# A change to a kernel

A Trainium2 kernel in raw Bass. Each change is traced through the code before it is run; then its result is given, and at the end why.

## The inputs

From the reference program:

~~~python
kernel_name = 'mk_adaln_d1_jaxref_r2_e56152'
_drawn_inputs = setup_inputs
def setup_inputs(seed: int=0):
    np.random.seed(seed)
    _w = jnp.asarray
    def _L0_attn_setup():
        import jax, jax.numpy as jnp
        import numpy as np
        EPS = 1e-12
        key = jax.random.key(seed)
        k1, k2 = jax.random.split(key)
        b, n, d = (4, 2048, 512)
        x = jax.random.normal(k1, (b, n, d), dtype=jnp.float32)
        W_qkva = jax.random.normal(k2, (3 * d, d), dtype=jnp.float32) * 0.02
        gamma = jnp.ones((d,), dtype=jnp.float32)
        return {'x': x, 'W_qkva': W_qkva, 'gamma': gamma}
    _L0_attn_in = _L0_attn_setup()
    def _L0_ffn_setup():
        import jax, jax.numpy as jnp
        import numpy as np
        BLOCK = 16
        _GRID = jnp.array([0.0, 0.5, 1.0, 1.5, 2.0, 3.0, 4.0, 6.0], dtype=jnp.float32)
        _MID = jnp.array([0.25, 0.75, 1.25, 1.75, 2.5, 3.5, 5.0], dtype=jnp.float32)
        def fp4_quant_dequant(x):
            shape = x.shape
            xb = x.reshape(shape[:-1] + (shape[-1] // BLOCK, BLOCK))
            scale = jnp.max(jnp.abs(xb), axis=-1, keepdims=True) / 6.0
            scale = jnp.maximum(scale, jnp.float32(1e-12))
            xn = xb / scale
            idx = jnp.searchsorted(_MID, jnp.abs(xn))
            q = _GRID[idx] * jnp.sign(xn) * scale
            return q.reshape(shape)
        def fp4_linear(x, w):
            xq = fp4_quant_dequant(x)
            wq = fp4_quant_dequant(w)
            return jnp.einsum('bsk,nk->bsn', xq, wq)
        key = jax.random.key(seed)
        k1, k2, k3, k4 = jax.random.split(key, 4)
        H, I = (512, 1408)
        x = jax.random.normal(k1, (4, 2048, H), dtype=jnp.float32)
        w_gate = jax.random.normal(k2, (I, H), dtype=jnp.float32) * 0.02
        w_up = jax.random.normal(k3, (I, H), dtype=jnp.float32) * 0.02
        w_down = jax.random.normal(k4, (H, I), dtype=jnp.float32) * 0.02
        return {'x': x, 'w_gate': w_gate, 'w_up': w_up, 'w_down': w_down}
    _L0_ffn_in = _L0_ffn_setup()
    _L0_c = _w((lambda *s: np.random.randn(*s).astype(np.float32) * 0.05)(2, 512))
    _L0_wmod = _w((lambda *s: np.random.randn(*s).astype(np.float32) * 0.05)(512, 6 * 512) * 512 ** (-0.5))
    _d = {'L0_attn_x': _L0_attn_in['x'], 'L0_attn_W_qkva': _L0_attn_in['W_qkva'], 'L0_attn_gamma': _L0_attn_in['gamma'], 'L0_ffn_w_gate': _L0_ffn_in['w_gate'], 'L0_ffn_w_up': _L0_ffn_in['w_up'], 'L0_ffn_w_down': _L0_ffn_in['w_down'], 'L0_c': _L0_c, 'L0_wmod': _L0_wmod}
    _x0 = _d['L0_attn_x']
    _d['L0_attn_x'] = jax.random.normal(jax.random.fold_in(jax.random.key(seed), 1), (2, 4096, 512), dtype=_x0.dtype)
    del _x0
    return _d
def setup_inputs(seed=0):
    import zlib
    import numpy as np
    out = dict(_drawn_inputs(seed))
    spreads = {'L0_attn_gamma': (1.0, 0.6)}
    factors = {'L0_ffn_w_gate': 2.689}
    for name, (base, spread) in spreads.items():
        noise = np.random.default_rng([zlib.crc32(name.encode()), seed]).standard_normal(out[name].shape)
        drawn = base * np.exp(spread * noise) if base else spread * noise
        out[name] = jnp.asarray(drawn.astype(out[name].dtype))
    for name, factor in factors.items():
        out[name] = (out[name] * factor).astype(out[name].dtype)
    return out
~~~

## The kernel

This version passes the check below. Parts that the changes do not touch are left out, as marked.

~~~python
from contextlib import ExitStack
import concourse.bass as bass
from concourse import mybir
ALU = mybir.AluOpType
ACT = mybir.ActivationFunctionType
AX = mybir.AxisListType
F32 = mybir.dt.float32
F16 = mybir.dt.float16
I32 = mybir.dt.int32
P = 128
LN_EPS = 1e-5
NORM_EPS = 1e-12
# ... lines 13 to 21 left out
def adaln_block_kernel(nc, x, w_qkva, gamma, w_gate, w_up, w_down, c, w_mod, out):
    B, S, D = x.shape
    F = w_gate.shape[0]
    KD = D // P
    KF = F // P
# ... lines 27 to 29 left out
    NT = S // P
    CH = D // P
    NQ = 3 * CH
    CHUNKS = [(s, min(GT, F - s)) for s in range(0, F, GT)]
    NC = len(CHUNKS)
    NBX, NBF = D // BLOCK, F // BLOCK
    assert D == GT and F % P == 0 and NC == 3 and NG % 2 == 0 and NT % 2 == 0
    x1_dram = nc.dram_tensor("x1_scratch", (B, S, D), F32, kind="Internal").ap()
    x_group = x.rearrange("b (g j p) d -> (b g) p j d", p=P, j=NJ)
    x1_group = x1_dram.rearrange("b (g j p) d -> (b g) p j d", p=P, j=NJ)
    x1_tile = x1_dram.rearrange("b (t p) d -> (b t) p d", p=P)
    out_tile = out.rearrange("b (t p) d -> (b t) p d", p=P)
    with ExitStack() as ctx:
        def sb(name, shape, dt=F32):
            return ctx.enter_context(nc.sbuf_tensor(name, shape, dt))
        def sem(name):
            return ctx.enter_context(nc.semaphore(name))
        wq_hi, wq_lo = (sb(f"wq_{h}", [P, KD, 3 * D], F16) for h in ("hi", "lo"))
        wgu_hi, wgu_lo = (sb(f"wgu_{h}", [P, KD, 2 * F], F16) for h in ("hi", "lo"))
        wd_hi, wd_lo = (sb(f"wd_{h}", [P, KF, D], F16) for h in ("hi", "lo"))
        one_ca, sa, one_cb, sbb, gb = (sb(n, [P, B, D]) for n in ("one_ca", "sa", "one_cb", "sbb", "gb"))
        ident = sb("ident", [P, P])
# ... lines 52 to 60 left out
        def col(name, n=1):
            if name not in cols:
                cols[name] = (sum(k for _, k in cols.values()), n)
            at, n = cols[name]
            assert at + n <= 64
            return small[:, at:at + n]
# ... lines 67 to 72 left out
        bank = [ctx.enter_context(nc.psum_tensor(f"bank{n}", [P, 512], F32)) for n in range(8)]
        LEAD = 3
        def wait(eng, s, value):
            if not (isinstance(value, int) and value <= 0):
                eng.wait_ge(s, value)
        def groups(eng, body):
            for b in range(B):
                for g in range(LEAD):
                    body(b * NG + g, g % 2, b, g == 0, False)
                with eng.Fori(b * NG + LEAD, b * NG + NG - 1, 2) as i:
                    body(i, 1, b, False, False)
                    body(i + 1, 0, b, False, False)
                body(b * NG + NG - 1, 1, b, False, True)
        def tiles(eng, body):
# ... lines 87 to 99 stand in the diff
        ga_size = view(CH * B).rearrange("p (c b) -> p c b", b=B)
        c_loaded, wmod_loaded, wq_loaded = sem("c_loaded"), sem("wmod_loaded"), sem("wq_loaded")
        ident_zero, ident_ready = sem("ident_zero"), sem("ident_ready")
        silu_ready, c_wide_ready = sem("silu_ready"), sem("c_wide_ready")
        mod_ready, mod_copied = sem("mod_ready"), sem("mod_copied")
        vec_turned = sem("vec_turned")
# ... lines 106 to 109 left out
        ROWS = [(part, dst, add) for part, dst, add in
                ((1, one_ca, 1.0), (0, sa, 0.0), (4, one_cb, 1.0), (3, sbb, 0.0), (5, gb, 0.0))]
        MOD = [(b, *row) for row in ROWS for b in range(B)]
        NMOD = len(MOD)
        with nc.Block() as block:
            @block.sync
            def _(sp):
                sp.dma_start(vec_rows[0:B * KD, :], c.rearrange("b (k p) -> (b k) p", p=P)).then_inc(c_loaded, 16)
                sp.dma_start(vec_rows[B * KD:NV, :], gamma.rearrange("(k p) -> k p", p=P)).then_inc(c_loaded, 16)
                sp.dma_start(wq_nat, w_qkva.rearrange("(n p) k -> p n k", p=P)).then_inc(wq_loaded, 16)
                sp.dma_start(wmod, w_mod.rearrange("(k p) n -> p k n", p=P)).then_inc(wmod_loaded, 16)
            @block.gpsimd
            def _(pool):
                pool.memset(ident[:, :], 0.0).then_inc(ident_zero, 1)
# ... lines 124 to 127 left out
                pool.affine_select(out=ident[:, :], in_=ident[:, :], compare_op=ALU.not_equal, fill=1.0,
# ... lines 129 to 133 left out
            def _(act):
                act.wait_ge(vec_turned, 1)
                act.activation(silu_c[:, :, :].rearrange("p k b -> p b k"),
                               bank[3][:, 0:B * KD].rearrange("p (b k) -> p b k", b=B), ACT.Silu).then_inc(silu_ready, 1)
                act.wait_ge(silu_ready, 1)
                act.activation(c_wide, silu_c[:, :, :].unsqueeze(3).broadcast_to([P, KD, B, P]),
                               ACT.Copy).then_inc(c_wide_ready, 1)
                act.wait_ge(gamma_scaled, 1)
                for n in range(KD * 3):
                    k, part = n // 3, n % 3
                    act.wait_ge(wq_turned, n + 1)
                    act.activation(wq_hi[:, k, part * D:(part + 1) * D], bank[4 + n % 4][:, :], ACT.Copy,
                                   scale=col("gamma_q", KD)[:, k:k + 1]).then_inc(wq_hi_ready, 1)
            @block.tensor
            def _(pe):
                pe.wait_ge(ident_ready, 1)
                pe.wait_ge(c_loaded, 32)
                pe.transpose(bank[3][:, 0:NV], vec_rows[:, :], ident[0:NV, 0:NV]).then_inc(vec_turned, 1)
                pe.wait_ge(wq_loaded, 16)
                for n in range(KD * 3):
                    k, part = n // 3, n % 3
                    if n >= 4:
                        pe.wait_ge(wq_split, n - 3)
                    for m in range(CH):
                        last = pe.transpose(bank[4 + n % 4][:, m * P:(m + 1) * P],
                                            wq_nat[:, part * CH + m, k * P:(k + 1) * P], ident[:, :])
# ... lines 160 to 170 left out
                for m in range(CH):
                    for k in range(KD):
                        at = 2 * D + m * P
# ... lines 174 to 177 left out
            def _(dve):
                step = [0]
                def then(ins):
                    step[0] += 1
                    ins.then_inc(setup_step, 1)
                    dve.wait_ge(setup_step, step[0])
# ... lines 184 to 202 left out
                for n in range(KD * 3):
                    k, part = n // 3, n % 3
                    at = slice(part * D, (part + 1) * D)
                    dve.wait_ge(wq_hi_ready, n + 1)
                    dve.scalar_tensor_tensor(wq_lo[:, k, at], bank[4 + n % 4][:, :], col("gamma_q", KD)[:, k:k + 1],
                                             wq_hi[:, k, at], ALU.mult, ALU.subtract).then_inc(wq_split, 1)
                for n, (b, part, dst, add) in enumerate(MOD):
                    dve.wait_ge(mod_ready, n + 1)
                    dve.tensor_scalar(dst[:, b, :], bank[n % 3][:, :], add, None, ALU.add).then_inc(mod_copied, 1)
# ... lines 212 to 245 left out
        for n, (w, at, width) in enumerate(PIECES):
            if w < 2:
                t0, nt = at // D, width // D
                for k in range(KD):
                    dst = [half[:, k, w * F + t0 * P:w * F + (t0 + nt) * P] for half in (wgu_hi, wgu_lo)]
                    TURNS.append((n, dst, [at + t * D + k * P for t in range(nt)]))
            else:
                m = at // F
                for k0 in range(0, KF, 4):
                    nk = min(4, KF - k0)
                    dst = [half[:, k0:k0 + nk, m * P:(m + 1) * P] for half in (wd_hi, wd_lo)]
# ... lines 257 to 270 left out
        with nc.Block() as block:
# ... lines 272 to 296 left out
            def _(act):
                def hi(t):
                    act.wait_ge(w_turned, t + 1)
                    act.activation(TURNS[t][1][0], turn_out(t), ACT.Copy).then_inc(w_hi_ready, 1)
# ... lines 301 to 323 left out
            def _(dve):
# ... lines 325 to 329 left out
                step = [0]
                def then(ins):
                    step[0] += 1
                    ins.then_inc(wk_step, 1)
                    dve.wait_ge(wk_step, step[0])
# ... lines 335 to 350 left out
                for n, (w, at, width) in enumerate(PIECES):
# ... lines 352 to 357 left out
                    dve.tensor_reduce(s, blocks, AX.X, ALU.max, apply_absolute_value=True).then_inc(wamax_ready, 1)
# ... lines 359 to 410 left out
        with nc.Block() as block:
            @block.sync
            def _(sp):
                def load_x(i, p):
                    wait(sp, xhat_ready, NJ * (i - 1))
                    sp.dma_start(xs[p], x_group[i]).then_inc(xs_loaded[p], 16)
                load_x(0, 0)
                load_x(1, 1)
                def group(i, p, b, first, last):
                    if not (b == B - 1 and last):
                        if not (b == B - 1 and isinstance(i, int) and i + 2 >= NGA):
                            sp.wait_ge(xhat_ready, NJ * (i + 1))
                            sp.dma_start(xs[p], x_group[i + 2]).then_inc(xs_loaded[p], 16)
                    if not (b == 0 and first):
                        sp.wait_ge(x1_ready, NJ * i)
                        sp.dma_start(x1_group[i - 1], xr[1 - p]).then_inc(x1_stored[1 - p], 16)
                    if not (b == 0 and first):
                        wait(sp, x1_stored[p], 8 * (i - p))
                    sp.dma_start(xr[p], x_group[i]).then_inc(xr_loaded[p], 16)
# ... lines 430 to 438 left out
                sp.wait_ge(x1_ready, NJ * NGA)
                sp.dma_start(x1_group[NGA - 1], xr[1]).then_inc(x1_stored[1], 16)
                for p in range(2):
                    sp.wait_ge(x1_stored[p], 8 * NGA)
            @block.gpsimd
            def _(pool):
                def adaln(i, p, b):
                    pool.wait_ge(mv_ready, NJ * (i + 1))
                    pool.tensor_tensor(rstd[:, p, :], mv[:, p, :, 1], ln_eps[:, 0:NJ], ALU.add).then_inc(var_ready, 1)
                    pool.wait_ge(var_ready, i + 1)
                    pool.tensor_tensor(rstd[:, p, :], rstd[:, p, :], minus_half[:, 0:NJ], ALU.pow).then_inc(rstd_ready, 1)
                    pool.wait_ge(rstd_ready, i + 1)
                    pool.tensor_tensor(shift[:, p, :], mv[:, p, :, 0], rstd[:, p, :], ALU.mult).then_inc(mr_ready, 1)
                    pool.wait_ge(mr_ready, i + 1)
                    pool.tensor_tensor(shift[:, p, :], shift[:, p, :], minus_one[:, 0:NJ], ALU.mult).then_inc(shift_ready, 1)
                    for j in range(NJ):
                        pool.wait_ge(xhat_ready, NJ * i + j + 1)
                        pool.tensor_tensor(u[p][:, j, :], u[p][:, j, :], one_ca[:, b, :], ALU.mult).then_inc(ca_ready, 1)
                        pool.wait_ge(ca_ready, NJ * i + j + 1)
                        pool.tensor_tensor(u[p][:, j, :], u[p][:, j, :], sa[:, b, :], ALU.add).then_inc(h_ready, 1)
                    pool.wait_ge(ssq_ready, NJ * (i + 1))
                    pool.tensor_tensor(spare[:, 0:1], spare[:, 1:2], spare[:, 2:3], ALU.mult)
                    pool.tensor_scalar(rnorm[:, p, :], ssq[:, p, :], NORM_EPS ** 2, None, ALU.max).then_inc(ssq_kept, 1)
                    pool.wait_ge(ssq_kept, i + 1)
                    pool.tensor_tensor(rnorm[:, p, :], rnorm[:, p, :], minus_half[:, 0:NJ], ALU.pow).then_inc(pow_ready, 1)
                    pool.wait_ge(pow_ready, i + 1)
                    pool.tensor_tensor(spare[:, 0:1], spare[:, 1:2], spare[:, 2:3], ALU.mult)
                    pool.tensor_scalar(rnorm[:, p, :], rnorm[:, p, :], float(D) ** 0.5 * 2.0 ** U_BITS, None,
                                       ALU.mult).then_inc(rnorm_ready, 1)
# ... lines 468 to 473 left out
            def _(act):
                def apply(i, p):
                    act.wait_ge(shift_ready, i + 1)
                    wait(act, xs_loaded[p], 8 * (i - p) + 16)
                    wait(act, uT_turned, KD * (i - 1))
                    for j in range(NJ):
                        act.activation(u[p][:, j, :], xs[p][:, j, :], ACT.Identity, scale=rstd[:, p, j:j + 1],
                                       bias=shift[:, p, j:j + 1]).then_inc(xhat_ready, 1)
                def squares(i, p):
                    for j in range(NJ):
                        act.wait_ge(h_ready, NJ * i + j + 1)
                        wait(act, ssq_ready, NJ * i + j)
# ... lines 486 to 492 left out
                def hi(i, p):
                    for k in range(KD):
                        act.wait_ge(uT_turned, KD * i + k + 1)
                        if k == 0:
                            wait(act, q_ready, CH * (i - 1))
                        act.activation(uT_hi[p][:, k, :], t_bank[k % 2][:, :], ACT.Copy).then_inc(uT_hi_ready, 1)
                def decays(i, m):
                    act.wait_ge(a_ready, CH * i + m + 1)
                    wait(act, state_ready, CH * i + m - 1)
# ... lines 502 to 507 left out
                def group(i, p, b, first, last):
                    more = not (b == B - 1 and last)
# ... lines 510 to 523 left out
            def _(pe):
                def turn_u(i, p):
                    pe.wait_ge(u_ready, NJ * (i + 1))
                    for k in range(KD):
                        if k < 2:
                            wait(pe, x1_ready, NJ * (i - 2) + 3 + k)
                            wait(pe, uT_ready, KD * i - 1 + k)
# ... lines 531 to 536 left out
                def products(i, p, m):
                    if m == 0:
                        pe.wait_ge(uT_ready, KD * (i + 1))
                    wait(pe, mix_ready, CH * i + m - 1)
                    for part, dst, ready in ((2, a_bank, a_ready), (1, kv_bank, kv_ready), (0, q_bank, q_ready)):
                        at = slice(part * D + m * P, part * D + (m + 1) * P)
# ... lines 543 to 548 left out
                        last.then_inc(ready, 1)
# ... lines 550 to 575 left out
            def _(dve):
                def stats(i, p):
                    wait(dve, xs_loaded[p], 8 * (i - p) + 16)
                    wait(dve, shift_ready, i - 1)
                    for j in range(NJ):
                        dve.bn_stats(bn[:, p, j, :], xs[p][:, j, :]).then_inc(bn_ready, 1)
                def mean_var(i, p):
                    for j in range(NJ):
                        dve.bn_aggr(mv[:, p, j, :], bn[:, p, j, :]).then_inc(mv_ready, 1)
# ... lines 585 to 589 left out
                def mix(i, p, b, m, first):
                    dve.wait_ge(decay_ready, CH * i + m + 1)
                    dve.wait_ge(kv_ready, CH * i + m + 1)
                    dve.tensor_tensor_scan(state[m], decay[m % 2], kv_bank[m % 2][:, :],
                                           0.0 if first else state[m][:, GT - 1:GT],
# ... lines 595 to 597 left out
                    wait(dve, mix_turned, NJ * (i - 1))
                    dve.scalar_tensor_tensor(mixT[p][:, m, :], q_bank[m % 2][:, :], ga[:, m, b:b + 1], state[m],
                                             ALU.mult, ALU.mult).then_inc(mix_ready, 1)
                def add_x(i, p):
                    wait(dve, xr_loaded[p], 8 * (i - p) + 16)
# ... lines 603 to 606 left out
                stats(0, 0)
                dve.wait_ge(bn_ready, NJ)
                mean_var(0, 0)
                stats(1, 1)
                dve.wait_ge(bn_ready, 2 * NJ)
                mean_var(1, 1)
                lo(0, 0)
                def group(i, p, b, first, last, has_second=True):
                    mix(i, p, b, 0, first)
                    mix(i, p, b, 1, first)
                    if not (b == 0 and first):
                        add_x(i - 1, 1 - p)
                    mix(i, p, b, 2, first)
                    if not (b == B - 1 and last):
                        lo(i + 1, 1 - p)
                    if has_second:
                        stats(i + 2, p)
                    mix(i, p, b, 3, first)
                    if has_second:
                        mean_var(i + 2, p)
                for b in range(B):
                    end = b == B - 1
                    for g in range(LEAD):
                        group(b * NG + g, g % 2, b, g == 0, False)
                    with dve.Fori(b * NG + LEAD, b * NG + NG - 3, 2) as i:
# ... lines 632 to 638 left out
        xn_in = [view(D) for _ in range(2)]
        x_res = [view(D) for _ in range(2)]
        xn = [view(D) for _ in range(2)]
# ... lines 642 to 644 left out
        xT_hi = [view(D // 2).bitcast(F16).rearrange("p (k t) -> p k t", k=KD) for _ in range(2)]
        xT_lo = [view(D // 2).bitcast(F16).rearrange("p (k t) -> p k t", k=KD) for _ in range(2)]
        h = [view(F) for _ in range(2)]
        y_h, e_h = view(F), view(F)
        s_h = [view(NBF) for _ in range(2)]
        r_h, sn_h = view(NBF), [view(NBF) for _ in range(2)]
        hT_hi = [view(F // 2).bitcast(F16).rearrange("p (k t) -> p k t", k=KF) for _ in range(2)]
        hT_lo = [view(F // 2).bitcast(F16).rearrange("p (k t) -> p k t", k=KF) for _ in range(2)]
        gated = [view(D) for _ in range(2)]
        fst = sb("fst", [P, 2, 16])
        BN, MEAN, VAR, RSTD, MR, SMAX, TWO_P, PH, DSC, HK = (slice(0, 6), slice(6, 7), slice(7, 8), slice(8, 9),
# ... lines 656 to 662 stand in the diff
        r_loaded = [sem(f"r_loaded{p}") for p in range(2)]
        o_stored = [sem(f"o_stored{p}") for p in range(2)]
        names = ("fbn fmv fvar frstd fmr fshift fxhat fcb fh xamax xs_ xr_ xz xy xe xt xn_ xsn xq xturn xhi xlo "
                 "gate up silu hid hamax hs hr hsmax htwo hp hz hy he ht hn hk hsn hq dsc hturn hhi hlo down gat fout")
        F_ = {n: sem("f_" + n) for n in names.split()}
        with nc.Block() as block:
            @block.sync
# ... lines 670 to 699 stand in the diff
                    pool.wait_ge(F_["fvar"], i + 1)
                    pool.tensor_tensor(st[:, RSTD], st[:, RSTD], minus_half[:, 0:1], ALU.pow).then_inc(F_["frstd"], 1)
                    pool.wait_ge(F_["frstd"], i + 1)
# ... lines 703 to 708 stand in the diff
                    pool.tensor_tensor(xn[p], xn[p], sbb[:, b, :], ALU.add).then_inc(F_["fh"], 1)
                def xq(i, p, b):
                    pool.wait_ge(F_["xs_"], i + 1)
                    pool.tensor_tensor(sn_x[p], s_x[p], col("x_minus_k", B)[:, b:b + 1].broadcast_to([P, NBX]),
                                       ALU.mult).then_inc(F_["xsn"], 1)
                    pool.wait_ge(F_["xsn"], i + 1)
                    pool.wait_ge(F_["xn_"], i + 1)
                    pool.tensor_tensor(xn[p].rearrange("p (b k) -> p b k", k=BLOCK),
                                       e_x.rearrange("p (b k) -> p b k", k=BLOCK),
                                       sn_x[p].unsqueeze(2).broadcast_to([P, NBX, BLOCK]), ALU.mult).then_inc(F_["xq"], 1)
                def h_scales(i, p):
                    pool.wait_ge(F_["htwo"], i + 1)
                    wait(pool, F_["hq"], i - 1)
                    pool.tensor_tensor(fst[:, p, HK], fst[:, p, TWO_P], h_minus[:, 0:1], ALU.mult).then_inc(F_["hk"], 1)
                    pool.wait_ge(F_["hk"], i + 1)
                    pool.tensor_tensor(sn_h[p], s_h[p], fst[:, p, HK].broadcast_to([P, NBF]),
                                       ALU.mult).then_inc(F_["hsn"], 1)
                    pool.wait_ge(F_["hp"], i + 1)
                    wait(pool, F_["gat"], i - 1)
                    pool.tensor_tensor(fst[:, p, DSC], fst[:, p, PH], col("down_scale"), ALU.mult).then_inc(F_["dsc"], 1)
                def add_x(i, p):
# ... lines 730 to 744 stand in the diff
                add_x(NTA - 1, 1)
            @block.scalar
            def _(act):
                def apply(i, p):
                    act.wait_ge(F_["fshift"], i + 1)
                    wait(act, f_loaded[p], 8 * (i - p) + 16)
                    wait(act, F_["xturn"], i - 1)
                    act.activation(xn[p], xn_in[p], ACT.Identity, scale=fst[:, p, RSTD],
                                   bias=fst[:, p, MR]).then_inc(F_["fxhat"], 1)
                def y_of_x(i, p):
                    act.wait_ge(F_["xz"], i + 1)
                    wait(act, F_["xn_"], i)
                    act.activation(y_x, xn[p], ACT.Copy, scale=2.0 ** -22).then_inc(F_["xy"], 1)
# ... lines 758 to 764 stand in the diff
                    q = (p * NC + n) % 2
                    act.wait_ge(F_["gate"], NC * i + n + 1)
                    if n == 0:
                        wait(act, F_["hturn"], len(HT) * (i - 1))
                    act.activation(h[p][:, at:at + w], g_bank[q][:, 0:w], ACT.Silu,
                                   scale=col("gate_scale", B)[:, b:b + 1]).then_inc(F_["silu"], 1)
                def h_hi(i, p, n):
# ... lines 772 to 801 stand in the diff
            @block.tensor
            def _(pe):
# ... lines 804 to 839 stand in the diff
                    m = 0
                    for n, (k0, nk) in enumerate(HT):
# ... lines 842 to 864 stand in the diff
                def stats(i, p):
                    st = fst[:, p, :]
                    wait(dve, f_loaded[p], 8 * (i - p) + 16)
                    wait(dve, F_["fxhat"], i - 1)
                    dve.bn_stats(st[:, BN], xn_in[p]).then_inc(F_["fbn"], 1)
                def mean_var(i, p):
# ... lines 871 to 901 stand in the diff
                    q = (p * NC + n) % 2
                    dve.wait_ge(F_["silu"], NC * i + n + 1)
# ... lines 904 to 942 stand in the diff
                                      ALU.mult).then_inc(F_["hq"], 1)
                def h_lo(i, p, n):
# ... lines 945 to 980 stand in the diff
                gate_out(NTA - 1, 1, B - 1)
_INS = ['L0_attn_x', 'L0_attn_W_qkva', 'L0_attn_gamma', 'L0_ffn_w_gate', 'L0_ffn_w_up', 'L0_ffn_w_down', 'L0_c',
        'L0_wmod']
_OUTS = [((2, 4096, 512), 'float32')]
def kernel(**inputs):
    import numpy as _np
# ... lines 987 to 1002 left out
~~~

## The check

Each version is built for the chip and then run in the instruction-level simulator with its race detector on. The run must end, and the outputs must be finite and agree with the reference within bounds. A version can fail by a data race, a semaphore race, a deadlock, NaN or inf, wrong values, a read of memory that it has not written, or a refusal by the build. The simulator fills memory that was never written with NaN and refuses most reads of bytes that still belong to an earlier tile.

## Change 1, to the kernel above

~~~diff
--- before.py
+++ after.py
@@ -87,13 +87,13 @@
             for b in range(B):
                 after = b + 1 if b + 1 < B else None
                 for t in range(LEAD):
-                    body(b * NT + t, t % 2, b, t == 0, False, b)
+                    body(b * NT + t, t % 2, b, t == 0, False, b, b)
                 with eng.Fori(b * NT + LEAD, b * NT + NT - 3, 2) as i:
-                    body(i, 1, b, False, False, b)
-                    body(i + 1, 0, b, False, False, b)
-                body(b * NT + NT - 3, 1, b, False, False, b)
-                body(b * NT + NT - 2, 0, b, False, False, after)
-                body(b * NT + NT - 1, 1, b, False, True, after)
+                    body(i, 1, b, False, False, b, b)
+                    body(i + 1, 0, b, False, False, b, b)
+                body(b * NT + NT - 3, 1, b, False, False, b, after)
+                body(b * NT + NT - 2, 0, b, False, False, after, after)
+                body(b * NT + NT - 1, 1, b, False, True, after, after)
         wmod = view(KD * 6 * D).rearrange("p (k n) -> p k n", k=KD)
         wq_nat = view(NQ * D).rearrange("p (n k) -> p n k", n=NQ)
         c_wide = view(KD * B * P).rearrange("p (k b m) -> p k b m", k=KD, b=B)
@@ -656,7 +656,7 @@
                                                          slice(9, 10), slice(10, 11), slice(11, 12), slice(12, 13),
                                                          slice(13, 14), slice(14, 15))
         NTA = B * NT
-        g_bank, up_bank, ft_bank, d_bank = bank[0:2], bank[2:4], bank[4:6], bank[6:8]
+        g_bank, up_bank, ft_bank, d_bank = bank[0:2], bank[2:4], bank[4:7], bank[7]
         HT = [(k0, min(4, KF - k0)) for k0 in range(0, KF, 4)]
         assert len(HT) == NC
         f_loaded = [sem(f"f_loaded{p}") for p in range(2)]
@@ -670,30 +670,31 @@
             def _(sp):
                 sp.dma_start(xn_in[0], x1_tile[0]).then_inc(f_loaded[0], 16)
                 sp.dma_start(xn_in[1], x1_tile[1]).then_inc(f_loaded[1], 16)
-                def tile(i, p, b, more=True, start=False):
+                def tile(i, p, more=True, start=False):
                     if more:
-                        sp.wait_ge(F_["fxhat"], i + 1)
-                        sp.dma_start(xn_in[p], x1_tile[i + 2]).then_inc(f_loaded[p], 16)
+                        sp.wait_ge(F_["fxhat"], i + 2)
+                        sp.dma_start(xn_in[1 - p], x1_tile[i + 3]).then_inc(f_loaded[1 - p], 16)
                     if not start:
                         sp.wait_ge(F_["fout"], i)
                         sp.dma_start(out_tile[i - 1], gated[1 - p]).then_inc(o_stored[1 - p], 16)
                     wait(sp, F_["fout"], i - 1)
                     sp.dma_start(x_res[p], x1_tile[i]).then_inc(r_loaded[p], 16)
+                sp.wait_ge(F_["fxhat"], 1)
+                sp.dma_start(xn_in[0], x1_tile[2]).then_inc(f_loaded[0], 16)
                 for t in range(LEAD):
-                    tile(t, t % 2, 0, True, t == 0)
-                with sp.Fori(LEAD, NTA - 3, 2) as i:
-                    tile(i, 1, 0)
-                    tile(i + 1, 0, 0)
-                tile(NTA - 3, 1, 1)
-                tile(NTA - 2, 0, 1, False)
-                tile(NTA - 1, 1, 1, False)
+                    tile(t, t % 2, True, t == 0)
+                with sp.Fori(LEAD, NTA - 5, 2) as i:
+                    tile(i, 1)
+                    tile(i + 1, 0)
+                for t in range(NTA - 5, NTA):
+                    tile(t, t % 2, t + 3 < NTA)
                 sp.wait_ge(F_["fout"], NTA)
                 sp.dma_start(out_tile[NTA - 1], gated[1]).then_inc(o_stored[1], 16)
                 for p in range(2):
                     sp.wait_ge(o_stored[p], 8 * NTA)
             @block.gpsimd
             def _(pool):
-                def adaln(i, p, b):
+                def shifts(i, p):
                     st = fst[:, p, :]
                     pool.wait_ge(F_["fmv"], i + 1)
                     pool.tensor_tensor(st[:, RSTD], st[:, VAR], ln_eps[:, 0:1], ALU.add).then_inc(F_["fvar"], 1)
@@ -703,6 +704,7 @@
                     pool.tensor_tensor(st[:, MR], st[:, MEAN], st[:, RSTD], ALU.mult).then_inc(F_["fmr"], 1)
                     pool.wait_ge(F_["fmr"], i + 1)
                     pool.tensor_tensor(st[:, MR], st[:, MR], minus_one[:, 0:1], ALU.mult).then_inc(F_["fshift"], 1)
+                def adaln(i, p, b):
                     pool.wait_ge(F_["fxhat"], i + 1)
                     pool.tensor_tensor(xn[p], xn[p], one_cb[:, b, :], ALU.mult).then_inc(F_["fcb"], 1)
                     pool.wait_ge(F_["fcb"], i + 1)
@@ -730,15 +732,21 @@
                     pool.wait_ge(F_["gat"], i + 1)
                     wait(pool, r_loaded[p], 8 * (i - p) + 16)
                     pool.tensor_tensor(gated[p], gated[p], x_res[p], ALU.add).then_inc(F_["fout"], 1)
-                adaln(0, 0, 0)
+                for i in range(2):
+                    shifts(i, i)
+                    adaln(i, i, 0)
                 xq(0, 0, 0)
-                adaln(1, 1, 0)
-                def tile(i, p, b, first, last, ahead2):
-                    if not (b == B - 1 and last):
-                        xq(i + 1, 1 - p, b + last)
+                xq(1, 1, 0)
+                shifts(2, 0)
+                adaln(2, 0, 0)
+                def tile(i, p, b, first, last, b2, b3):
                     h_scales(i, p)
-                    if ahead2 is not None:
-                        adaln(i + 2, p, ahead2)
+                    if b3 is not None:
+                        shifts(i + 3, 1 - p)
+                    if b2 is not None:
+                        xq(i + 2, p, b2)
+                    if b3 is not None:
+                        adaln(i + 3, 1 - p, b3)
                     if not (b == 0 and first):
                         add_x(i - 1, 1 - p)
                 tiles(pool, tile)
@@ -758,7 +766,7 @@
                 def x_hi(i, p):
                     act.wait_ge(F_["xturn"], i + 1)
                     wait(act, F_["up"], NC * (i - 1))
-                    act.activation(xT_hi[p].rearrange("p k t -> p (k t)"), ft_bank[1][:, :],
+                    act.activation(xT_hi[p].rearrange("p k t -> p (k t)"), ft_bank[0][:, :],
                                    ACT.Copy).then_inc(F_["xhi"], 1)
                 def silu(i, p, b, n):
                     at, w = CHUNKS[n]
@@ -772,30 +780,33 @@
                     k0, nk = HT[n]
                     act.wait_ge(F_["hturn"], len(HT) * i + n + 1)
                     act.activation(hT_hi[p][:, k0:k0 + nk, :].rearrange("p k t -> p (k t)"),
-                                   ft_bank[n % 2][:, 0:nk * P], ACT.Copy).then_inc(F_["hhi"], 1)
+                                   ft_bank[n][:, 0:nk * P], ACT.Copy).then_inc(F_["hhi"], 1)
                 def y_of_h(i, p):
                     act.wait_ge(F_["hz"], i + 1)
                     wait(act, F_["hn"], i)
                     act.activation(y_h, h[p], ACT.Copy, scale=2.0 ** -22).then_inc(F_["hy"], 1)
                 apply(0, 0)
+                apply(1, 1)
                 y_of_x(0, 0)
-                apply(1, 1)
                 x_hi(0, 0)
-                def tile(i, p, b, first, last, ahead2):
-                    more = not (b == B - 1 and last)
-                    if more:
-                        y_of_x(i + 1, 1 - p)
-                    silu(i, p, b, 0)
+                y_of_x(1, 1)
+                apply(2, 0)
+                silu(0, 0, 0, 0)
+                def tile(i, p, b, first, last, b2, b3):
                     silu(i, p, b, 1)
+                    silu(i, p, b, 2)
                     if not (b == 0 and first):
                         for n in range(len(HT)):
                             h_hi(i - 1, 1 - p, n)
-                    if more:
+                    if not (b == B - 1 and last):
                         x_hi(i + 1, 1 - p)
-                    silu(i, p, b, 2)
                     y_of_h(i, p)
-                    if ahead2 is not None:
-                        apply(i + 2, p)
+                    if b2 is not None:
+                        y_of_x(i + 2, p)
+                    if not (b == B - 1 and last):
+                        silu(i + 1, 1 - p, b + last, 0)
+                    if b3 is not None:
+                        apply(i + 3, 1 - p)
                 tiles(act, tile)
                 for n in range(len(HT)):
                     h_hi(NTA - 1, 1, n)
@@ -804,36 +815,34 @@
                 def turn_x(i, p):
                     pe.wait_ge(F_["xq"], i + 1)
                     wait(pe, F_["xlo"], i)
-                    wait(pe, F_["hlo"], len(HT) * (i - 2) + 2)
+                    wait(pe, F_["hlo"], len(HT) * (i - 2) + 1)
                     for k in range(KD):
-                        last = pe.transpose(ft_bank[1][:, k * P:(k + 1) * P], xn[p][:, k * P:(k + 1) * P], ident[:, :])
+                        last = pe.transpose(ft_bank[0][:, k * P:(k + 1) * P], xn[p][:, k * P:(k + 1) * P], ident[:, :])
                     last.then_inc(F_["xturn"], 1)
-                def gate_up(i, p, n):
+                def product(i, p, n, part, dst, ready):
                     at, w = CHUNKS[n]
-                    q = (p * NC + n) % 2
+                    cut = slice(part * F + at, part * F + at + w)
+                    m = 0
+                    for k in range(KD):
+                        for v, wt in ((xT_hi, wgu_hi), (xT_hi, wgu_lo), (xT_lo, wgu_hi)):
+                            last = pe.matmul(dst[(p * NC + n) % 2][:, 0:w], v[p][:, k, :], wt[:, k, cut],
+                                             start=(m == 0), stop=(m == 3 * KD - 1))
+                            m += 1
+                    last.then_inc(ready, 1)
+                def gate(i, p, n):
                     if n == 0:
                         pe.wait_ge(F_["xlo"], i + 1)
                     wait(pe, F_["hid"], NC * i + n - 1)
-                    for part, dst, ready in ((0, g_bank, "gate"), (1, up_bank, "up")):
-                        cut = slice(part * F + at, part * F + at + w)
-                        m = 0
-                        for k in range(KD):
-                            for v, wt in ((xT_hi, wgu_hi), (xT_hi, wgu_lo), (xT_lo, wgu_hi)):
-                                last = pe.matmul(dst[q][:, 0:w], v[p][:, k, :], wt[:, k, cut],
-                                                 start=(m == 0), stop=(m == 3 * KD - 1))
-                                m += 1
-                        last.then_inc(F_[ready], 1)
-                def turn_h(i, p, i1):
+                    product(i, p, n, 0, g_bank, F_["gate"])
+                def up(i, p, n):
+                    product(i, p, n, 1, up_bank, F_["up"])
+                def turn_h(i, p):
                     pe.wait_ge(F_["hq"], i + 1)
+                    pe.wait_ge(F_["xlo"], i + 2 if not (isinstance(i, int) and i == NTA - 1) else NTA)
+                    wait(pe, F_["hlo"], len(HT) * i)
                     for n, (k0, nk) in enumerate(HT):
-                        if n == 0:
-                            wait(pe, F_["hlo"], len(HT) * i)
-                        elif n == 1:
-                            pe.wait_ge(F_["xlo"], i1)
-                        else:
-                            pe.wait_ge(F_["hlo"], len(HT) * i + 1)
                         for k in range(nk):
-                            last = pe.transpose(ft_bank[n % 2][:, k * P:(k + 1) * P],
+                            last = pe.transpose(ft_bank[n][:, k * P:(k + 1) * P],
                                                 h[p][:, (k0 + k) * P:(k0 + k + 1) * P], ident[:, :])
                         last.then_inc(F_["hturn"], 1)
                 def down(i, p):
@@ -842,23 +851,26 @@
                         pe.wait_ge(F_["hlo"], len(HT) * i + n + 1)
                         for k in range(k0, k0 + nk):
                             for v, wt in ((hT_hi, wd_hi), (hT_hi, wd_lo), (hT_lo, wd_hi)):
-                                last = pe.matmul(d_bank[p][:, :], v[p][:, k, :], wt[:, k, :],
+                                last = pe.matmul(d_bank[:, :], v[p][:, k, :], wt[:, k, :],
                                                  start=(m == 0), stop=(m == 3 * KF - 1))
                                 m += 1
                     last.then_inc(F_["down"], 1)
                 turn_x(0, 0)
-                def tile(i, p, b, first, last, ahead2):
-                    gate_up(i, p, 0)
-                    gate_up(i, p, 1)
+                def tile(i, p, b, first, last, b2, b3):
+                    gate(i, p, 0)
+                    up(i, p, 0)
+                    gate(i, p, 1)
+                    up(i, p, 1)
+                    gate(i, p, 2)
                     if not (b == 0 and first):
-                        turn_h(i - 1, 1 - p, i + 1)
+                        turn_h(i - 1, 1 - p)
+                    up(i, p, 2)
                     if not (b == B - 1 and last):
                         turn_x(i + 1, 1 - p)
-                    gate_up(i, p, 2)
                     if not (b == 0 and first):
                         down(i - 1, 1 - p)
                 tiles(pe, tile)
-                turn_h(NTA - 1, 1, NTA)
+                turn_h(NTA - 1, 1)
                 down(NTA - 1, 1)
             @block.vector
             def _(dve):
@@ -871,31 +883,40 @@
                     dve.bn_aggr(fst[:, p, 6:8], fst[:, p, BN]).then_inc(F_["fmv"], 1)
                 def blocks(t):
                     return t.rearrange("p (b k) -> p b k", k=BLOCK)
-                def quantise_x(i, p):
+                def x_max(i, p):
                     dve.wait_ge(F_["fh"], i + 1)
                     wait(dve, F_["xsn"], i - 1)
                     dve.tensor_reduce(s_x[p], blocks(xn[p]), AX.X, ALU.max,
                                       apply_absolute_value=True).then_inc(F_["xamax"], 1)
+                def x_scale(i, p):
                     dve.wait_ge(F_["xamax"], i + 1)
                     dve.tensor_scalar(s_x[p], s_x[p], 1.0 / 6.0, SCALE_EPS, ALU.mult, ALU.max).then_inc(F_["xs_"], 1)
+                def x_recip(i, p):
                     dve.wait_ge(F_["xs_"], i + 1)
                     dve.reciprocal(r_x, s_x[p]).then_inc(F_["xr_"], 1)
+                def x_z(i, p):
                     dve.wait_ge(F_["xr_"], i + 1)
                     dve.scalar_tensor_tensor(blocks(xn[p]), blocks(xn[p]), Z_FACTOR,
                                              r_x.unsqueeze(2).broadcast_to([P, NBX, BLOCK]),
                                              ALU.mult, ALU.mult).then_inc(F_["xz"], 1)
+                def x_exponent(i, p):
                     dve.wait_ge(F_["xz"], i + 1)
                     wait(dve, F_["xq"], i)
                     dve.tensor_scalar(e_x.bitcast(I32), xn[p].bitcast(I32), EXPONENT, HALF_BIT,
                                       ALU.bitwise_and, ALU.bitwise_or).then_inc(F_["xe"], 1)
+                def x_magic(i, p):
                     dve.wait_ge(F_["xe"], i + 1)
                     dve.wait_ge(F_["xy"], i + 1)
                     dve.scalar_tensor_tensor(y_x, e_x, MAGIC, y_x, ALU.max, ALU.add).then_inc(F_["xt"], 1)
+                def x_round(i, p):
                     dve.wait_ge(F_["xt"], i + 1)
                     dve.scalar_tensor_tensor(e_x, e_x, MAGIC, y_x, ALU.max, ALU.subtract).then_inc(F_["xn_"], 1)
+                def quantise_x(i, p):
+                    for step in (x_max, x_scale, x_recip, x_z, x_exponent, x_magic, x_round):
+                        step(i, p)
                 def x_lo(i, p):
                     dve.wait_ge(F_["xhi"], i + 1)
-                    dve.tensor_tensor(xT_lo[p].rearrange("p k t -> p (k t)"), ft_bank[1][:, :],
+                    dve.tensor_tensor(xT_lo[p].rearrange("p k t -> p (k t)"), ft_bank[0][:, :],
                                       xT_hi[p].rearrange("p k t -> p (k t)"), ALU.subtract).then_inc(F_["xlo"], 1)
                 def hidden(i, p, b, n):
                     at, w = CHUNKS[n]
@@ -904,39 +925,45 @@
                     dve.wait_ge(F_["up"], NC * i + n + 1)
                     dve.scalar_tensor_tensor(h[p][:, at:at + w], up_bank[q][:, 0:w], col("up_scale", B)[:, b:b + 1],
                                              h[p][:, at:at + w], ALU.mult, ALU.mult).then_inc(F_["hid"], 1)
-                def quantise_h(i, p, ahead2):
-                    st = fst[:, p, :]
+                def h_max(i, p):
                     dve.wait_ge(F_["hid"], NC * (i + 1))
                     wait(dve, F_["hsn"], i - 1)
                     dve.tensor_reduce(s_h[p], blocks(h[p]), AX.X, ALU.max,
                                       apply_absolute_value=True).then_inc(F_["hamax"], 1)
+                def h_scale(i, p):
                     dve.wait_ge(F_["hamax"], i + 1)
                     dve.tensor_scalar(s_h[p], s_h[p], 1.0 / 6.0, SCALE_EPS, ALU.mult, ALU.max).then_inc(F_["hs"], 1)
+                def h_largest(i, p):
+                    dve.wait_ge(F_["hs"], i + 1)
+                    wait(dve, F_["dsc"], i - 1)
+                    dve.tensor_reduce(fst[:, p, SMAX], s_h[p], AX.X, ALU.max).then_inc(F_["hsmax"], 1)
+                def h_recip(i, p):
                     dve.wait_ge(F_["hs"], i + 1)
                     dve.reciprocal(r_h, s_h[p]).then_inc(F_["hr"], 1)
-                    wait(dve, F_["dsc"], i - 1)
-                    dve.tensor_reduce(st[:, SMAX], s_h[p], AX.X, ALU.max).then_inc(F_["hsmax"], 1)
+                def h_power(i, p):
+                    st = fst[:, p, :]
                     dve.wait_ge(F_["hsmax"], i + 1)
                     dve.tensor_scalar(st[:, TWO_P].bitcast(I32), st[:, SMAX].bitcast(I32), EXPONENT, EXPONENT,
                                       ALU.bitwise_and, ALU.bitwise_xor).then_inc(F_["htwo"], 1)
                     dve.tensor_scalar(st[:, PH].bitcast(I32), st[:, SMAX].bitcast(I32), EXPONENT, None,
                                       ALU.bitwise_and).then_inc(F_["hp"], 1)
+                def h_z(i, p):
                     dve.wait_ge(F_["hr"], i + 1)
                     dve.scalar_tensor_tensor(blocks(h[p]), blocks(h[p]), Z_FACTOR,
                                              r_h.unsqueeze(2).broadcast_to([P, NBF, BLOCK]),
                                              ALU.mult, ALU.mult).then_inc(F_["hz"], 1)
+                def h_exponent(i, p):
                     dve.wait_ge(F_["hz"], i + 1)
                     dve.tensor_scalar(e_h.bitcast(I32), h[p].bitcast(I32), EXPONENT, HALF_BIT,
                                       ALU.bitwise_and, ALU.bitwise_or).then_inc(F_["he"], 1)
-                    if ahead2 is not None:
-                        stats(i + 2, p)
+                def h_magic(i, p):
                     dve.wait_ge(F_["he"], i + 1)
                     dve.wait_ge(F_["hy"], i + 1)
                     dve.scalar_tensor_tensor(y_h, e_h, MAGIC, y_h, ALU.max, ALU.add).then_inc(F_["ht"], 1)
+                def h_round(i, p):
                     dve.wait_ge(F_["ht"], i + 1)
                     dve.scalar_tensor_tensor(e_h, e_h, MAGIC, y_h, ALU.max, ALU.subtract).then_inc(F_["hn"], 1)
-                    if ahead2 is not None:
-                        mean_var(i + 2, p)
+                def h_quantised(i, p):
                     dve.wait_ge(F_["hn"], i + 1)
                     dve.wait_ge(F_["hsn"], i + 1)
                     dve.tensor_tensor(blocks(h[p]), blocks(e_h), sn_h[p].unsqueeze(2).broadcast_to([P, NBF, BLOCK]),
@@ -945,36 +972,60 @@
                     k0, nk = HT[n]
                     dve.wait_ge(F_["hhi"], len(HT) * i + n + 1)
                     dve.tensor_tensor(hT_lo[p][:, k0:k0 + nk, :].rearrange("p k t -> p (k t)"),
-                                      ft_bank[n % 2][:, 0:nk * P],
+                                      ft_bank[n][:, 0:nk * P],
                                       hT_hi[p][:, k0:k0 + nk, :].rearrange("p k t -> p (k t)"),
                                       ALU.subtract).then_inc(F_["hlo"], 1)
                 def gate_out(i, p, b):
                     dve.wait_ge(F_["down"], i + 1)
                     dve.wait_ge(F_["dsc"], i + 1)
                     wait(dve, o_stored[p], 8 * (i - p))
-                    dve.scalar_tensor_tensor(gated[p], d_bank[p][:, :], fst[:, p, DSC], gb[:, b, :],
+                    dve.scalar_tensor_tensor(gated[p], d_bank[:, :], fst[:, p, DSC], gb[:, b, :],
                                              ALU.mult, ALU.mult).then_inc(F_["gat"], 1)
-                for i in range(2):
-                    stats(i, i)
+                for i in range(3):
+                    stats(i, i % 2)
                     dve.wait_ge(F_["fbn"], i + 1)
-                    mean_var(i, i)
-                quantise_x(0, 0)
+                    mean_var(i, i % 2)
+                    if i == 1:
+                        quantise_x(0, 0)
                 x_lo(0, 0)
-                def tile(i, p, b, first, last, ahead2):
-                    more = not (b == B - 1 and last)
-                    if more:
-                        quantise_x(i + 1, 1 - p)
-                    hidden(i, p, b, 0)
+                quantise_x(1, 1)
+                hidden(0, 0, 0, 0)
+                def tile(i, p, b, first, last, b2, b3):
                     hidden(i, p, b, 1)
                     if not (b == 0 and first):
                         for n in range(len(HT)):
                             h_lo(i - 1, 1 - p, n)
-                    if more:
+                    hidden(i, p, b, 2)
+                    if not (b == B - 1 and last):
                         x_lo(i + 1, 1 - p)
-                    hidden(i, p, b, 2)
-                    quantise_h(i, p, ahead2)
+                    def x_step(step):
+                        if b2 is not None:
+                            step(i + 2, p)
+                    h_max(i, p)
+                    x_step(x_max)
+                    h_scale(i, p)
+                    x_step(x_scale)
+                    h_recip(i, p)
+                    x_step(x_recip)
+                    h_largest(i, p)
+                    x_step(x_z)
+                    h_power(i, p)
+                    h_z(i, p)
+                    x_step(x_exponent)
+                    if b3 is not None:
+                        stats(i + 3, 1 - p)
+                    h_exponent(i, p)
+                    x_step(x_magic)
+                    h_magic(i, p)
+                    if b3 is not None:
+                        mean_var(i + 3, 1 - p)
+                    x_step(x_round)
+                    if not (b == B - 1 and last):
+                        hidden(i + 1, 1 - p, b + last, 0)
+                    h_round(i, p)
                     if not (b == 0 and first):
                         gate_out(i - 1, 1 - p, b - first)
+                    h_quantised(i, p)
                 tiles(dve, tile)
                 for n in range(len(HT)):
                     h_lo(NTA - 1, 1, n)
~~~

### Trace

**Step 1. The diff in order.**
- `tiles`: the body receives two look-ahead batches, b2 and b3.
- Banks: `ft_bank` becomes banks 4, 5, 6; `d_bank` becomes the single bank 7.
- SP: the load for tile i+3 goes into `xn_in[1-p]` after `fxhat` i+2. One extra load, for tile 2, precedes the tiles; the loop is `Fori(3, NTA-5, 2)`.
- Pool: `shifts` is split from `adaln`. Tile order is h_scales(i), shifts(i+3), xq(i+2), adaln(i+3), add_x(i-1).
- ACT: x_hi reads bank 4 and h_hi reads `ft_bank[n]`. Order is silu 1, silu 2, h_hi(i-1), x_hi(i+1), y_of_h(i), y_of_x(i+2), silu(i+1,0), apply(i+3).
- PE: gate and up are split. turn_h sits before up 2, and down uses one bank.
- DVE: the quantisers are cut into steps and interleaved; hidden(i+1,0) moves to the end of tile i.

**Step 2. Loop bounds.** B=2, S=4096, so NT=32 and NTA=64. `tiles` runs t=0..2, then `Fori` 3..27 with i+1 up to 28, then 29, 30, 31. At t=28, i+3=31 is in the same batch. At 29, b2=b (tile 31) and b3=after (tile 32). At 30 and 31 both are after. For the last batch this gives None exactly when i+2 or i+3 reaches 64. SP runs 0..2, then 3..58, then 59..63; `t + 3 < NTA` holds through 60, which loads 63. Parities 59→1 and 60→0 agree with `t % 2`.

**Step 3. Can `xn_in` be overwritten early?** Tile 2 goes to slot 0 after `wait_ge(F_["fxhat"], 1)`. Tile(0) loads 3 into slot 1 after fxhat 2. In general, i+3 replaces i+1 after apply(i+1). bn_stats(i+1) also read it, and apply follows fshift, fmv and fbn. Counts: tile 2 needs 8·2+16=32 on slot 0, and tile 3 needs 8·2+16=32 on slot 1; both are reached. Each earlier load on a semaphore was consumed before the next is issued, so no mixed DMA counts.

**Step 4. Small statistics.** stats(i+3) waits fxhat i+2, so apply(i+1), the last reader of that `fst` slot's RSTD and MR, is done. Pool's shifts(i+3) waits fmv i+4, which follows it. apply(i+3) writes `xn[1-p]` after xturn i+2, which is turn_x(i+1), the last reader of those bytes.

**Step 5. Bank 4 shared by x and h.** turn_x(i+1) waits xlo i+1 and hlo 3(i-1)+1. The latter is h_lo(i-1,0), which itself waited hhi, so both readers of h piece 0 are finished. turn_h(i-1) waits xlo i+1 (x_lo(i)) and hlo 3(i-1) (all three pieces of i-2), before writing banks 4, 5, 6. For i-1=0 the hlo wait is skipped and nothing is pending. The tail turn_h(63) waits xlo 64, hlo 189 and hq 64, all reachable.

**Step 6. Gate and up banks.** Chunk 3i+n uses bank parity (3p+n)%2. `wait(pe, F_["hid"], NC * i + n - 1)` covers the user two chunks before; hidden waited silu, so ACT's read is covered too. up(i,n) follows on PE under the same wait. x_hi(i+1) waits up 3i; gate's reads of `xT_hi` come earlier on PE, where the Trainium skill's TensorE page says matmuls complete in program order.

**Step 7. Moved silu(i+1,0).** It writes `h[1-p]`, last used by tile i-1. `F_["hturn"]` at 3i means turn_h(i-1) has read it. The last batch's extra call is guarded, and `b + last` picks the next batch at the boundary.

**Step 8. Do the preludes run through?** Pool: shifts 0, adaln 0, shifts 1, adaln 1, xq 0, xq 1, shifts 2, adaln 2. DVE gives fmv 2 before quantise_x(0); ACT issues apply 1 before y_of_x(0). stats(2) needs f_loaded[0]=32 and fxhat 1, both available. quantise_x(1) needs y_of_x(1), which follows x_hi(0). apply(2) needs fshift 3, after xq(1), after x_round(1). hidden(0,0) then needs silu(0,0), next on ACT. No cycle.

**Step 9. A middle tile, for a cycle.** DVE hidden(i,1) needs gate 1 and up 1, and silu 1. PE gate 2 needs hid 3i+1, given at the end of DVE tile i-1. turn_h(i-1) needs hq i, also from tile i-1. ACT h_hi follows silu 2, DVE h_lo follows it, then up 2 releases hidden(i,2). turn_x(i+1) needs xq i+2, which Pool issued in tile i-1. x_lo(i+1) can run.
x_max(i+2) needs fh i+3, Pool tile i-1, from apply(i+2) at the end of ACT tile i-1. x_magic(i+2) needs xy i+3; ACT's preceding y_of_h(i) needs hz i+1, and h_z(i) comes before x_magic on DVE. silu(i+1,0) needs gate(i+1,0), which follows down(i-1) and needs xlo i+2 and hid 3i+2; both precede. mean_var(i+3) is before hidden(i+1,0), so Pool shifts is fed.
Pool's xq(i+2) gets xn_ i+3 from x_round. h_quantised(i) needs hsn i+1, whose h_scales(i) comes first on Pool and wants only gat i-1. gate_out(i-1) needs down i, at the end of PE tile i, and dsc i. All close.

**Step 10. Scratch reuse.** x_exponent(i+2) waits xq i+2, so `e_x` of i+1 is consumed. y_of_x(i+2) waits xn_ i+2. `s_x[p]` is rewritten after xsn i+1, i.e. xq(i). `e_h` of tile i-1 was read by h_quantised; hq leads to hturn, hhi and the h_lo wait before h_exponent(i). `h_largest` keeps dsc i-1, so TWO_P and PH are free.

**Step 11. Bank 7: may down(j) start over gate_out(j-1)'s read?** With two banks the distance was two tiles. down waits only hlo 3j+n+1, and turn_h(j) waits hq j+1. No wait on gat j stands on PE; Pool's wait in h_scales(j) reaches only j-1. What does stand: gate_out(j-1) precedes `h_quantised(i, p)` on DVE in tile j, and h_lo(j,0) comes a tile later. PE cannot start down(j) until those later DVE instructions have completed.
The VectorE queue is strict FIFO, and a semaphore update fires on instruction completion. The skill warns that a same-engine read-after-write can be stale; this is a PSUM read followed by PE's write, gated on DVE instructions far behind the read. h_lo(j,0) itself starts only after PE transposes and an ACT copy that depend on h_quantised(j). The order holds if the detector counts FIFO completion. This leaves some risk.

**Step 12. Output side.** gate_out(i) waits o_stored 8(i-p), the store of i-2, issued in SP tile i-1 after fout i-1. add_x(i-2) supplies that in Pool tile i-1. `x_res[p]` is reloaded after fout i-1.

**Step 13. Weighing.** Bounds, counts, banks 4 to 6 and the wait graph close. Arithmetic and operands are unchanged, so values should hold. The riskiest access is down(j) writing bank 7 after gate_out(j-1); the closing lines are turn_h's `pe.wait_ge(F_["hq"], i + 1)` and down's hlo wait, by DVE order. The forecast is a pass, with a data race on bank 7 as the likeliest alternative.

Verdict before the run: it passes the check (chance of passing: 76 in 100).

### Result

The version passed the check.

## Why change 1 passed

A near version deadlocked:

~~~text
DeadlockException: Deadlock detected!
simulate(): machine quiescent with 15 timeline(s) still parked — deadlock:
  Core 0: PL waits for DVE, DVE waits for ACT, ACT waits for PL.
  The program has branches, so an instruction said to be still to come may never run.
  Core 0: PL is stuck at I-5962 (TensorTensor, kernel.py:700): f_fmv (Sem176) is 3 and must be >= 4. DVE I-9214 (BNStatsAggregate, kernel.py:878) would add 1, but 
~~~

From that version to this one:

~~~diff
--- before.py
+++ after.py
@@ -695,5 +695,5 @@
             @block.gpsimd
             def _(pool):
-                def adaln(i, p, b):
+                def shifts(i, p):
                     st = fst[:, p, :]
                     pool.wait_ge(F_["fmv"], i + 1)
@@ -705,4 +705,5 @@
                     pool.wait_ge(F_["fmr"], i + 1)
                     pool.tensor_tensor(st[:, MR], st[:, MR], minus_one[:, 0:1], ALU.mult).then_inc(F_["fshift"], 1)
+                def adaln(i, p, b):
                     pool.wait_ge(F_["fxhat"], i + 1)
                     pool.tensor_tensor(xn[p], xn[p], one_cb[:, b, :], ALU.mult).then_inc(F_["fcb"], 1)
@@ -732,15 +733,19 @@
                     wait(pool, r_loaded[p], 8 * (i - p) + 16)
                     pool.tensor_tensor(gated[p], gated[p], x_res[p], ALU.add).then_inc(F_["fout"], 1)
-                adaln(0, 0, 0)
-                adaln(1, 1, 0)
+                for i in range(2):
+                    shifts(i, i)
+                    adaln(i, i, 0)
                 xq(0, 0, 0)
                 xq(1, 1, 0)
+                shifts(2, 0)
                 adaln(2, 0, 0)
                 def tile(i, p, b, first, last, b2, b3):
+                    h_scales(i, p)
+                    if b3 is not None:
+                        shifts(i + 3, 1 - p)
+                    if b2 is not None:
+                        xq(i + 2, p, b2)
                     if b3 is not None:
                         adaln(i + 3, 1 - p, b3)
-                    h_scales(i, p)
-                    if b2 is not None:
-                        xq(i + 2, p, b2)
                     if not (b == 0 and first):
                         add_x(i - 1, 1 - p)
@@ -790,6 +795,4 @@
                 def tile(i, p, b, first, last, b2, b3):
                     silu(i, p, b, 1)
-                    if b3 is not None:
-                        apply(i + 3, 1 - p)
                     silu(i, p, b, 2)
                     if not (b == 0 and first):
@@ -803,4 +806,6 @@
                     if not (b == B - 1 and last):
                         silu(i + 1, 1 - p, b + last, 0)
+                    if b3 is not None:
+                        apply(i + 3, 1 - p)
                 tiles(act, tile)
                 for n in range(len(HT)):
~~~

The easiest place to break was the look-ahead for tile i+3. Statistics pass DVE → Pool → ACT, while ACT feeds DVE through `silu`. Each queue is in order, so an ACT wait on Pool's `fshift` must not stand before a `silu` that DVE needs before `mean_var(i + 3, 1 - p)`.

The near version placed `apply(i + 3, 1 - p)` between `silu(i, p, b, 1)` and `silu(i, p, b, 2)`. In tile 0, `apply(3)` needs `fshift` 4. Pool is stuck at `fmv` 3, needing 4, as the message says. The DVE instruction that would add it is `mean_var(3)`. It stands behind `hidden(0, 0, 0, 2)`, which needs `silu` 3, the activation queued behind `apply(3)`. The message gives the three-engine cycle; that DVE parks at this `hidden` is likely, from code order.

Here `apply` is last in the ACT tile, so `silu(0,2)`, `y_of_h(0)`, `y_of_x(2)` and `silu(1,0)` go first, and DVE reaches `mean_var(3)` before `hidden(1,0)`. Pool now runs `h_scales` and `shifts` first and keeps the `fxhat` wait in `adaln`, after `xq`. With the old ACT place, the Pool reorder alone would leave the cycle (not run). Whether the ACT move alone suffices is not run.

The deciding rule is the code's wait graph plus in-order queues; the Trainium skill's TensorE page states that the ScalarE and VectorE queues are strict FIFO.

On a chip. No chip run of this version is shown, and a pass in the simulator leaves that open.

The trace in hindsight. The forecast was right. Step 9 decided it: it placed `mean_var(i+3)` before `hidden(i+1,0)` and found Pool's `shifts` fed. It did not trace the `fshift` wait of `apply(i+3)` or say that its place last in the ACT tile breaks the cycle. Step 9 is false in "wants only gat i-1": `h_scales(i)` also waits `htwo` i+1, `hq` i-1 and `hp` i+1. `h_power(i)` supplies `htwo` and `hp`, and `h_quantised(i-2)`, two tiles back, supplies `hq`, so its conclusion stands. Step 11's bank 7 doubt is settled for the checker: no race was reported, and `hq` j+1 and `hlo` follow `gate_out(j-1)` on DVE. No step rests on left-out lines.

To carry over. When look-ahead work is moved between in-order engine queues, check for each moved wait that its producer chain needs nothing queued behind that wait on the same engine, starting with the first steady tile.
